# A change to a kernel

A Trainium2 kernel in raw Bass. Each change is traced through the code before it is run; then its result is given, and at the end why.

## The inputs

From the reference program:

~~~python
kernel_name = 'mk_vit_tower_postln_d4_tok_img768_r4_233254'
~~~

The reference program's inputs, by name, type and shape:

~~~text
x: float32 [32, 3, 84, 84]
L0_tok_offset_w: float32 [512, 3, 16, 16]
L0_tok_offset_b: float32 [512]
L0_tok_dconv_w: float32 [192, 3, 16, 16]
L0_tok_bn_gamma: float32 [192]
L0_tok_bn_beta: float32 [192]
L0_attn_Wq: float32 [192, 192]
L0_attn_Wkv: float32 [192, 192]
L0_attn_Wo_ctx: float32 [192, 192]
L0_attn_bo_ctx: float32 [192]
L0_attn_Wo_lat: float32 [192, 192]
L0_attn_bo_lat: float32 [192]
L0_attn_ln_g: float32 [16]
L0_attn_ln_b: float32 [16]
L0_ffn_Wg: float32 [192, 8]
L0_ffn_W1: float32 [8, 192, 1024]
L0_ffn_W2: float32 [8, 512, 192]
L1_attn_Wq: float32 [768, 192]
L1_attn_bq: float32 [768]
L1_attn_Wk: float32 [192, 192]
L1_attn_bk: float32 [192]
L1_attn_Wv: float32 [192, 192]
L1_attn_bv: float32 [192]
L1_attn_A: float32 [16, 16]
L1_attn_id_bias: float32 [48, 16]
L1_attn_sink_scalars: float32 [48, 1, 1]
L1_attn_v_nulls: float32 [4, 192]
L1_attn_Wo: float32 [4, 192, 192]
L1_attn_bo: float32 [4, 192]
L1_ffn_Wg: float32 [8, 192]
L1_ffn_bg: float32 [8]
L1_ffn_Wqkv: float32 [576, 192]
L1_ffn_bqkv: float32 [576]
L1_ffn_Wproj: float32 [192, 192]
L1_ffn_bproj: float32 [192]
L1_ffn_A: float32 [8, 16, 192]
L1_ffn_ba: float32 [8, 16]
L1_ffn_Bm: float32 [8, 576, 16]
L1_ffn_bb: float32 [8, 576]
L2_attn_qkv_w: float32 [576, 192]
L2_attn_proj_w: float32 [192, 192]
L2_attn_proj_b: float32 [192]
L2_ffn_gate_weight: float32 [16, 192]
L2_ffn_Wg: float32 [16, 768, 192]
L2_ffn_Wu: float32 [16, 768, 192]
L2_ffn_Wd: float32 [16, 192, 768]
L2_ffn_Ws_g: float32 [384, 192]
L2_ffn_Ws_u: float32 [384, 192]
L2_ffn_Ws_d: float32 [192, 384]
L3_attn_Wq: float32 [192, 192]
L3_attn_bq: float32 [192]
L3_attn_Wk: float32 [192, 192]
L3_attn_bk: float32 [192]
L3_attn_Wv: float32 [192, 192]
L3_attn_bv: float32 [192]
L3_attn_Wp: float32 [192, 192]
L3_attn_bp: float32 [192]
L3_ffn_W_qkv: float32 [576, 192]
L3_ffn_b_qkv: float32 [576]
L3_ffn_W_gate: float32 [8, 192]
L3_ffn_b_gate: float32 [8]
L3_ffn_A: float32 [8, 16, 192]
L3_ffn_B_lora: float32 [8, 576, 16]
L3_ffn_W_proj: float32 [192, 192]
L3_ffn_b_proj: float32 [192]
~~~

## The kernel

This version passes the check below. Parts that the changes do not touch are left out, as marked.

~~~python
from contextlib import ExitStack, contextmanager
import numpy as np
import concourse.bass as bass
from concourse import mybir
F32 = mybir.dt.float32
U32 = mybir.dt.uint32
TO_INTEGER = 1.5 * 2 ** 23
ALU = mybir.AluOpType
ACT = mybir.ActivationFunctionType
AX_X = mybir.AxisListType.X
IMAGES, TOKENS, DIM = 32, 25, 192
HEADS, HEAD_DIM = 12, 16
QUAD = 32
IMG_PER_TILE = 4
P = QUAD * IMG_PER_TILE
TILES = IMAGES // IMG_PER_TILE
# ... lines 17 to 22 left out
class Tower:
    def __init__(self, nc, ctx, ins):
        self.nc, self.ctx, self.ins = nc, ctx, ins
# ... lines 26 to 37 left out
    def sb(self, name, shape):
        return self.scope.enter_context(self.nc.sbuf_tensor(self.prefix + name, shape, F32))
# ... lines 40 to 49 left out
    def sem(self, name):
        s = self.nc.alloc_semaphore(name=self.prefix + name)
        self.sems.append(s)
        return s
# ... lines 54 to 93 left out
def rope_attention(tw, name, w, fetch):
# ... lines 95 to 115 left out
    with ExitStack() as ctx:
        def sb(nm, shape):
            return ctx.enter_context(nc.sbuf_tensor(name + nm, shape, F32))
        def pb(nm, shape):
            return ctx.enter_context(nc.psum_tensor(name + nm, shape, F32))
# ... lines 121 to 275 left out
        def _(dve):
# ... lines 277 to 282 left out
            for c, kind in enumerate(KINDS):
                mark = nc.vector.memset(outT[HALF:HALF + 1, :, c, 0, :, kind], 1.0)
            mark.then_inc(ones_ready, 1)
            def turn(f, b):
# ... lines 287 to 289 left out
                pair = lambda x: x.rearrange("p (s i n) -> p s i n", s=2, n=TOKENS)
                nc.vector.tensor_tensor(pair(parts[:, f % 2, b].rearrange("p s n -> p (s n)")), pair(bank_of[b][:, 0:2 * PAIR_TOKENS]),
# ... lines 292 to 362 left out
        def _(act):
# ... lines 364 to 388 left out
            def store_out(t):
# ... lines 390 to 393 left out
                for c, kind in enumerate(KINDS):
                    last = nc.scalar.copy(outT[0:HALF, t % 2, c, :, :, kind], ps_outT.rearrange("q (k j n) -> q k j n", k=HALVES, n=QUAD)[:, :, :, kind])
# ... lines 396 to 443 left out
def attention(tw, name, kind, w, given=None):
# ... lines 445 to 449 left out
    adapted, unit = kind == "adapted", kind == "unit"
# ... lines 451 to 464 left out
    with ExitStack() as ctx:
        def sb(nm, shape):
            return ctx.enter_context(nc.sbuf_tensor(name + nm, shape, F32))
        def pb(nm, shape):
            return ctx.enter_context(nc.psum_tensor(name + nm, shape, F32))
# ... lines 470 to 852 left out
def branch_attention(tw, name, w):
# ... lines 854 to 878 left out
    with ExitStack() as ctx:
        def sb(nm, shape):
            return ctx.enter_context(nc.sbuf_tensor(name + nm, shape, F32))
        def pb(nm, shape):
            return ctx.enter_context(nc.psum_tensor(name + nm, shape, F32))
# ... lines 884 to 1247 left out
            act.wait_ge(kappa_ready, 2)
            nc.scalar.activation(kappa[:], kappa[:], ACT.Silu, scale=gate_scale).then_inc(kappa_ready, 1)
            for b in range(-1, PAIRS):
                f, s, t = b + 1, 2 * b, 2 * b + 2
                back, ahead = b >= 0, f < PAIRS
                if back:
                    nc.scalar.preload_act_table_set("natural_log_exp_and_others")
                    soften(s)
                if ahead:
                    store_values(t)
                if back:
                    soften(s + 1)
                if ahead:
                    store_values(t + 1)
                if back:
                    gate(s)
                    gate(s + 1)
                if back:
                    store_out(s)
                    store_out(s + 1)
                if f + 1 < PAIRS:
                    store_tokens(f + 1)
        @block.gpsimd
        def _(pool):
            nc.gpsimd.memset(wq[HALF:P], 0.0).then_inc(wq_cleared, 1)
            pool.wait_ge(wq_cleared, 1)
            nc.gpsimd.memset(kT[:], 0.0).then_inc(cleared, 1)
            nc.gpsimd.memset(outT[:], 0.0).then_inc(cleared, 1)
            pool.wait_ge(sink_scaled, 1)
            flat = sink_rows[:].rearrange("p g a d -> p (g a d)")
            nc.gpsimd.tensor_copy(v_heads[:].rearrange("p z j g a d -> p (z j) (g a d)"),
                                  flat.unsqueeze(1).to_broadcast([P, 4 * IMG_PER_TILE, GROUPS * OUT_COLS])).then_inc(sinks_ready, 1)
            def scale_keys(t):
                z, half = t % 2, HEAD_DIM // 2
                pool.wait_ge(k_var, t + 1)
                nc.gpsimd.tensor_tensor(k_norm[:, z], k_norm[:, z], tw.minus_half[:].to_broadcast([P, HEADS]), ALU.pow).then_inc(k_rstd, 1)
                pool.wait_ge(k_rstd, t + 1)
                if t >= 2:
                    pool.wait_ge(kT_in_psum, t - 1)
                spread = lambda n: k_norm[:, z].unsqueeze(2).to_broadcast([P, HEADS, n])
                nc.gpsimd.tensor_tensor(k_tok[:, z, :, 0, :], k_flat[:, z], spread(HEAD_DIM), ALU.mult)
                nc.gpsimd.tensor_tensor(k_tok[:, z, :, 1, 0:half], k_flat[:, z, :, half:], spread(half), ALU.mult)
                nc.gpsimd.tensor_tensor(k_tok[:, z, :, 1, half:], k_flat[:, z, :, 0:half], spread(half), ALU.mult).then_inc(k_scaled, 1)
            for t in range(TILES):
                scale_keys(t)
PATCH = 16
GRID = 5
TILE_TOKENS = IMG_PER_TILE * TOKENS
KPOINTS = PATCH * PATCH
KHALVES = KPOINTS // P
CHANNELS = 3
IMAGE = 84
MARGIN = 2
WINDOW = PATCH + 2 * MARGIN
HALF_COLS = PATCH // KHALVES
WINDOW_X = HALF_COLS + 2 * MARGIN
COVER_Y = -(-IMAGE // WINDOW)
COVER_X = -(-IMAGE // WINDOW_X)
PADDED = MARGIN + max(COVER_Y * WINDOW, COVER_X * WINDOW_X)
SLABS = CHANNELS * KPOINTS // P
ROWS_Y = IMG_PER_TILE * WINDOW
SAMPLE_BUFFERS = 4
COPIES = 4
# ... lines 1311 to 1328 stand in the diff
        return B + t + 1
    def tiles(eng, step):
        with eng.Fori(0, TILES // 2) as pair:
            step(2 * pair, 0, pair)
            step(2 * pair + 1, 1, pair)
    with tw.scratch(), nc.psum_tensor("ps_conv", [P, 2, 512], F32) as ps_conv, nc.psum_tensor("ps_turn", [P, 2, 512], F32) as ps_turn, nc.psum_tensor("ps_far", [1, 512], F32) as ps_far:
        extreme = tw.sb("far_extreme", [TILE_TOKENS, 2, 2])
        outside = tw.sb("far_outside", [TILE_TOKENS, 2, 2])
# ... lines 1337 to 1343 stand in the diff
                src = ins["patchesT"].rearrange("(s q) (t n) -> t q s n", q=P, n=TILE_TOKENS)
                def step(t, p, pair):
                    sp.wait_ge(s["conv_in_psum"], n(t) - 2)
# ... lines 1347 to 1357 stand in the diff
                    pe.wait_ge(loaded[p], 16 * (pair + 1))
                    pe.wait_ge(s["biased"], n(t) - 2)
                    for c in range(SLABS):
                        mm = nc.tensor.matmul(ps_conv[0:TILE_TOKENS, p, :], patches[:, p, c, :], w["offset_w"][:, c, :], start=(c == 0), stop=(c == SLABS - 1))
                    mm.then_inc(s["conv_in_psum"], 1)
                def turn(t, p):
                    pe.wait_ge(s["pos"], n(t))
                    pe.wait_ge(s["posT"], n(t) - 2)
                    for h in range(KHALVES):
                        mm = nc.tensor.transpose(ps_turn[:, p, h * TILE_TOKENS:(h + 1) * TILE_TOKENS], pos[:, p, 1, h * P:(h + 1) * P],
                                                 tw.identity[0:TILE_TOKENS, 0:TILE_TOKENS])
                    mm.then_inc(s["turned"], 1)
                convolve(0, 0, 0)
                with pe.Fori(0, TILES // 2 - 1) as pair:
                    convolve(2 * pair + 1, 1, pair)
                    turn(2 * pair, 0)
                    convolve(2 * pair + 2, 0, pair + 1)
                    turn(2 * pair + 1, 1)
                convolve(TILES - 1, 1, TILES // 2 - 1)
                turn(TILES - 2, 0)
                turn(TILES - 1, 1)
                pe.wait_ge(joined, 1)
                nc.tensor.transpose(ps_far[:, 0:TILE_TOKENS], any_row[:], tw.identity[0:TILE_TOKENS, 0:TILE_TOKENS]).then_inc(far_turned, 1)
            @block.vector
            def _(dve):
                for x in names:
                    dve.sem_inc(s[x], B)
                def step(t, p, pair):
                    both = lambda x: x.rearrange("n a k -> n (a k)")
                    dve.wait_ge(s["conv_in_psum"], n(t))
                    dve.wait_ge(s["turned"], n(t) - 2)
                    nc.vector.tensor_tensor(both(pos[:, p]), ps_conv[0:TILE_TOKENS, p, :], w["offset_b"][0:TILE_TOKENS, :], ALU.add).then_inc(s["biased"], 1)
                    dve.wait_ge(s["biased"], n(t))
                    nc.vector.tensor_tensor(both(pos[:, p]), both(pos[:, p]), w["base"][:], ALU.add).then_inc(s["pos"], 1)
                    dve.wait_ge(s["pos"], n(t))
                    dve.wait_ge(s["rel_saved"], n(t) - 2)
                    for h in range(KHALVES):
                        half = slice(h * P, (h + 1) * P)
                        x = nc.vector.tensor_scalar(rel[:, p, 1, half], pos[:, p, 1, half], w["origin"][:, 1 + h:2 + h], None, ALU.subtract)
                    x.then_inc(s["rel_x"], 1)
                    nc.vector.tensor_scalar(rel[:, p, 0, :], pos[:, p, 0, :], w["origin"][:, 0:1], None, ALU.subtract).then_inc(s["rel_y"], 1)
                    nc.vector.tensor_copy(k.pos_y[:, t, :], pos[:, p, 0, :])
                    dve.wait_ge(s["rel_y"], n(t))
                    nc.vector.tensor_reduce(k.range[:, 0, t, :], rel[:, p], AX_X, ALU.min)
                    nc.vector.tensor_reduce(k.range[:, 1, t, :], rel[:, p], AX_X, ALU.max).then_inc(s["range"], 1)
                tiles(dve, step)
                dve.wait_ge(s["range"], n(TILES - 1))
                nc.vector.tensor_reduce(extreme[:, 0], k.range[:, 0].rearrange("n t a -> n a t"), AX_X, ALU.min).then_inc(reduced, 1)
                nc.vector.tensor_reduce(extreme[:, 1], k.range[:, 1].rearrange("n t a -> n a t"), AX_X, ALU.max).then_inc(reduced, 1)
                dve.wait_ge(reduced, 2)
                nc.vector.tensor_scalar(outside[:, 0], extreme[:, 0], 0.0, None, ALU.is_lt).then_inc(compared, 1)
                nc.vector.tensor_scalar(outside[:, 1, 0:1], extreme[:, 1, 0:1], float(WINDOW - 1), None, ALU.is_gt).then_inc(compared, 1)
                nc.vector.tensor_scalar(outside[:, 1, 1:2], extreme[:, 1, 1:2], float(WINDOW_X - 1), None, ALU.is_gt).then_inc(compared, 1)
                dve.wait_ge(compared, 3)
                nc.vector.tensor_reduce(any_row[:], outside[:].rearrange("n a b -> n (a b)"), AX_X, ALU.max).then_inc(joined, 1)
                dve.wait_ge(far_turned, 1)
                nc.vector.tensor_reduce(k.far[:], ps_far[:, 0:TILE_TOKENS], AX_X, ALU.max).then_inc(far_known, 1)
                dve.wait_ge(far_known, 1)
            @block.scalar
            def _(act):
                def step(t, p, pair):
                    act.wait_ge(s["turned"], n(t))
                    nc.scalar.copy(k.pos_xT[:, :, t, :], ps_turn[:, p, 0:KHALVES * TILE_TOKENS].rearrange("q (h n) -> q h n", h=KHALVES)).then_inc(s["posT"], 1)
                    act.wait_ge(s["rel_y"], n(t))
                    for j in range(IMG_PER_TILE):
                        own = rel[TOKENS * j:TOKENS * (j + 1), p, 0, :].unsqueeze(1).to_broadcast([TOKENS, COPIES, KPOINTS])
                        act.dma_start(k.rel_d[0].rearrange("t j r n c -> t j n r c")[t][j], own).then_inc(saved[p], 16)
                tiles(act, step)
            @block.gpsimd
            def _(pool):
                def step(t, p, pair):
                    pool.wait_ge(s["range"], n(t))
                    pool.wait_ge(saved[p], 16 * IMG_PER_TILE * (pair + 1))
# ... lines 1431 to 1445 stand in the diff
    B = BUFFERS
    def one_pass(eng, step, first, wy, wx):
        with eng.Fori(0, GRID) as ho:
            with eng.Fori(0, TILES // BUFFERS) as group:
                for p in range(BUFFERS):
                    step(first + ho * TILES + BUFFERS * group + p, ho, BUFFERS * group + p, p, wy, wx)
    def near_or_far(eng, step, before_far=None, at_end=None, near_pass=None):
        far = eng.value_load(k.far[0:1, 0:1], min_val=0, max_val=1)
        with eng.If(far == 0):
            near_pass() if near_pass else one_pass(eng, lambda *a: step(NEAR, *a), 0, 0, 0)
            if at_end:
                at_end(NEAR, GRID * TILES)
        with eng.Else():
            if before_far:
                before_far()
            with eng.Fori(0, COVER_Y) as wy:
                with eng.Fori(0, COVER_X) as wx:
                    one_pass(eng, lambda *a: step(FAR, *a), (wy * COVER_X + wx) * (GRID * TILES), wy, wx)
            if at_end:
                at_end(FAR, COVER_Y * COVER_X * GRID * TILES)
    def all_loaded(eng, kind, what, i, p):
        each = 16 * (IMG_PER_TILE if what == "pixels" and kind == FAR else 1)
        eng.wait_ge(loads[kind][what][p], each // BUFFERS * (i - p + BUFFERS))
    with tw.scratch():
        hat_y, strip = k.hat_y, k.strip
        window = strip[:, :, :, :, 0:WINDOW_X]
        hat_x = tw.sb("hat_x", [P, BUFFERS, SLOTS * IMG_PER_TILE, WINDOW_X])
        product = tw.sb("product", [P, 2, SLOTS * cols])
        part = tw.sb("part", [P, KHALVES, CHANNELS, GRID * IMG_PER_TILE])
        moved_places = product[0:TILE_TOKENS].rearrange("q b n -> q (b n)")[:, 0:TILES * KPOINTS].rearrange("q (t n) -> q t n", t=TILES)
        with nc.psum_tensor("ps_rows", [P, 2, 4, 512], F32) as ps, nc.Block() as block:
            @block.sync
            def _(sp):
# ... lines 1479 to 1503 stand in the diff
                            for r in range(COPIES):
                                sp.dma_start(k.rel_d[1 + wy].rearrange("t j r n c -> j r n t c")[j][r], moved_places[TOKENS * j:TOKENS * (j + 1)]).then_inc(saved, 16)
                    sp.wait_ge(saved, 16 * COVER_Y * IMG_PER_TILE * COPIES)
                near_or_far(sp, step, store_places, near_pass=near_pass)
            @block.scalar
            def _(act):
                def step(kind, i, ho, t, p, wy, wx):
                    n, s = B + i + 1, sems[kind]
                    all_loaded(act, kind, "places", i, p)
                    y = hat_y[0:ROWS_Y, p].rearrange("q w c -> q (w c)")
                    nc.scalar.activation(y, y, ACT.Abs, bias=w["minus_row"][0:ROWS_Y, :]).then_inc(s["hat_y_abs"], 1)
                    act.wait_ge(s["hat_x_sub"], n)
                    x = hat_x[:, p].rearrange("q w x -> q (w x)")
                    nc.scalar.activation(x, x, ACT.Abs).then_inc(s["hat_x_abs"], 1)
                    act.wait_ge(s["hat_y_abs"], n)
                    nc.scalar.activation(y, y, ACT.Relu, scale=-1.0, bias=1.0).then_inc(s["hat_y"], 1)
                near_or_far(act, step)
            @block.gpsimd
            def _(pool):
                def step(kind, i, ho, t, p, wy, wx):
                    n, s = B + i + 1, sems[kind]
                    pool.wait_ge(s["multiplied"], n - BUFFERS)
                    for h in range(KHALVES):
                        shape = [P, GRID, IMG_PER_TILE, WINDOW_X]
                        places = k.pos_xT[:, h, t, :].rearrange("q (j g) -> q g j", j=IMG_PER_TILE)[:, bass.ds(ho * GRID, GRID), :]
                        grid = w["window_x"][:, h].unsqueeze(2) if kind == NEAR else w["cover_x"][:, wx, :].unsqueeze(1).unsqueeze(1)
                        x = nc.gpsimd.tensor_tensor(hat_x[:, p, h * GRID * IMG_PER_TILE:(h + 1) * GRID * IMG_PER_TILE, :].rearrange("q (g j) x -> q g j x", j=IMG_PER_TILE), places.unsqueeze(3).to_broadcast(shape),
                                                    grid.to_broadcast(shape), ALU.subtract)
                    x.then_inc(s["hat_x_sub"], 1)
                    finish(kind, n - 1, (p - 1) % BUFFERS)
                def finish(kind, n, p):
                    s = sems[kind]
                    pool.wait_ge(s["hat_x_abs"], n)
                    pool.sem_inc(s["hat_x_taken"], 1)
                    x = hat_x[:, p].rearrange("q w x -> q (w x)")
                    nc.gpsimd.tensor_scalar(x, x, 1.0, 1.0, ALU.min, ALU.subtract).then_inc(s["hat_x"], 1)
                nc.gpsimd.memset(hat_x[:, BUFFERS - 1], 1.0).then_inc(last_cleared, 1)
                pool.wait_ge(last_cleared, 1)
                near_or_far(pool, step, at_end=lambda kind, steps: finish(kind, B + steps, BUFFERS - 1))
            @block.tensor
            def _(pe):
                def step(kind, i, ho, t, p, wy, wx):
                    n, s = B + i + 1, sems[kind]
                    pe.wait_ge(s["hat_y"], n)
                    all_loaded(pe, kind, "pixels", i, p)
                    pe.wait_ge(s["multiplied"], n - 2)
                    for h in range(KHALVES):
                        for g in range(GRID):
                            bank, at = divmod(h * GRID + g, PER_BANK)
                            left = PATCH * g + HALF_COLS * h
                            rhs = strip[:, p, :, :, left:left + WINDOW_X] if kind == NEAR else window[:, p]
                            mm = nc.tensor.matmul(ps[:, p % 2, bank, at * cols:(at + 1) * cols], hat_y[:, p, g, h * P:(h + 1) * P], rhs.rearrange("q j c x -> q (j c) x"), start=True, stop=True)
                    mm.then_inc(s["rows_in_psum"], 1)
                near_or_far(pe, step)
            @block.vector
            def _(dve):
                for s in sems.values():
                    for x in names:
                        dve.sem_inc(s[x], B)
                def move_places():
                    nc.vector.memset(k.samples[:], 0.0).then_inc(cleared, 1)
                    dve.wait_ge(cleared, 1)
                    for wy in range(COVER_Y):
                        if wy:
                            dve.wait_ge(saved, 16 * wy * IMG_PER_TILE * COPIES)
                        nc.vector.tensor_scalar(moved_places, k.pos_y[:], float(WINDOW * wy), None, ALU.subtract).then_inc(moved, 1)
                    dve.wait_ge(saved, 16 * COVER_Y * IMG_PER_TILE * COPIES)
                def step(kind, i, ho, t, p, wy, wx):
                    n, s = B + i + 1, sems[kind]
                    dve.wait_ge(s["hat_x"], n + 1)
                    dve.wait_ge(s["rows_in_psum"], n)
                    dve.wait_ge(s["summed"], n - 2)
                    full = SLOTS // PER_BANK
                    for banks, slots in ((slice(0, full), slice(0, full * PER_BANK)), (slice(full, full + 1), slice(full * PER_BANK, SLOTS))):
                        n_banks, used = banks.stop - banks.start, (slots.stop - slots.start) // (banks.stop - banks.start)
                        split = lambda x: x.rearrange("q (b w c x) -> q b w c x", b=n_banks, c=CHANNELS, x=WINDOW_X)
                        weights = hat_x[:, p, slots.start * IMG_PER_TILE:slots.stop * IMG_PER_TILE].rearrange("q (b w) x -> q b w x", b=n_banks).unsqueeze(3)
                        last = nc.vector.tensor_tensor(split(product[:, p % 2, slots.start * cols:slots.stop * cols]),
                                                       ps[:, p % 2, banks, 0:used * cols].rearrange("q b (w c x) -> q b w c x", c=CHANNELS, x=WINDOW_X),
                                                       weights.to_broadcast([P, n_banks, used * IMG_PER_TILE, CHANNELS, WINDOW_X]), ALU.mult)
                    last.then_inc(s["multiplied"], 1)
                    dve.wait_ge(s["multiplied"], n)
                    into = k.samples[:, :, :, bass.ds((ho * TILES + t) * IMG_PER_TILE * GRID, IMG_PER_TILE * GRID)]
                    by_window = product[:, p % 2].rearrange("q (h w c x) -> q h w c x", h=KHALVES, c=CHANNELS, x=WINDOW_X)
                    if kind == NEAR:
                        nc.vector.tensor_reduce(into.rearrange("q h c w -> q h w c"), by_window, AX_X, ALU.add, negate=True).then_inc(s["summed"], 1)
                    else:
                        nc.vector.tensor_reduce(part[:].rearrange("q h c w -> q h w c"), by_window, AX_X, ALU.add, negate=True).then_inc(s["summed"], 1)
                        dve.wait_ge(s["summed"], n)
                        nc.vector.tensor_tensor(into, into, part[:], ALU.add).then_inc(s["added"], 1)
                near_or_far(dve, step, move_places)
def project_and_norm(tw, k, w, load_late):
# ... lines 1596 to 1599 left out
    with tw.scratch(), ExitStack() as ctx:
# ... lines 1601 to 1607 left out
        with nc.Block() as block:
            @block.sync
            def _(sp):
                load_late(sp)
            @block.gpsimd
            def _(pool):
                nc.gpsimd.memset(yT[:], 0.0).then_inc(s["cleared"], 1)
                nc.gpsimd.memset(tw.mean[:], 0.0)
                nc.gpsimd.memset(tw.rstd[:], 1.0)
            @block.tensor
            def _(pe):
                for o in range(HALVES):
                    for half in range(2):
                        i = 0
                        for c in range(CHANNELS):
                            for h in range(KHALVES):
                                rhs = k.samples[:, h, c, half * half_cols:(half + 1) * half_cols]
                                mm = nc.tensor.matmul(ps[:, o, half, 0:half_cols], w["dconv"][:, c, h, o * HALF:(o + 1) * HALF], rhs,
                                                      start=(i == 0), stop=(i == CHANNELS * KHALVES - 1))
                                i += 1
                        mm.then_inc(s["product_in_psum"], 1)
                for t in range(TILES):
                    pe.wait_ge(s["activated"], HALVES)
                    if t >= 2:
                        pe.wait_ge(s["y_ready"], t - 1)
                    for o in range(HALVES):
                        mm = nc.tensor.transpose(ps_y[:, t % 2, o * HALF:(o + 1) * HALF], yT[:, o, 4 * t:4 * t + 4, :], tw.identity[0:HALF, 0:HALF])
                    mm.then_inc(s["turned"], 1)
            @block.vector
            def _(dve):
                for o in range(HALVES):
                    for half in range(2):
                        dve.wait_ge(s["product_in_psum"], 2 * o + half + 1)
                        nc.vector.bn_stats(stats[:, o, half, :], ps[:, o, half, 0:half_cols]).then_inc(s["stats"], 1)
                dve.wait_ge(s["stats"], 4)
                for o in range(HALVES):
                    nc.vector.bn_aggr(moments[:, o, :], stats[:, o].rearrange("q a b -> q (a b)")).then_inc(s["aggregated"], 1)
                dve.wait_ge(s["rooted"], 1)
                nc.vector.reciprocal(rstd[:], rstd[:]).then_inc(s["inverted"], 1)
                dve.wait_ge(s["inverted"], 1)
                for o in range(HALVES):
                    nc.vector.tensor_scalar(normed[:, o, :].rearrange("q (a b j w) -> q a b w j", a=2, j=IMG_PER_TILE, w=GRID),
                                            ps[:, o, :, 0:half_cols].rearrange("q a (b w j) -> q a b w j", j=IMG_PER_TILE, w=GRID), moments[:, o, 0:1], rstd[:, o, :],
                                            ALU.subtract, ALU.mult).then_inc(s["normed"], 1)
                for t in range(TILES):
                    dve.wait_ge(s["turned"], t + 1)
                    nc.vector.tensor_copy(tw.y[:, t, :], ps_y[:, t % 2, 0:DIM]).then_inc(s["y_ready"], 1)
            @block.scalar
            def _(act):
                act.wait_ge(s["aggregated"], HALVES)
                nc.scalar.activation(rstd[:], moments[:, :, 1:2], ACT.Sqrt, bias=tw.eps[0:HALF, :]).then_inc(s["rooted"], 1)
                act.wait_ge(s["cleared"], 1)
                for o in range(HALVES):
                    act.wait_ge(s["normed"], o + 1)
                    nc.scalar.activation(yT[:, o, :, 0:TOKENS].rearrange("q i (h w) -> q h i w", h=GRID),
                                         normed[:, o, :].rearrange("q (h i w) -> q h i w", h=GRID, w=GRID), ACT.Gelu,
                                         scale=w["gamma"][:, o:o + 1], bias=w["beta"][:, o:o + 1]).then_inc(s["activated"], 1)
class Tokenizer:
    def __init__(self, tw):
        self.pos_y = tw.sb("pos_y", [TILE_TOKENS, TILES, KPOINTS])
        self.pos_xT = tw.sb("pos_xT", [P, KHALVES, TILES, TILE_TOKENS])
        self.far = tw.scope.enter_context(tw.nc.sbuf_tensor("far", [1, 1], mybir.dt.int32))
        self.range = tw.sb("range", [TILE_TOKENS, 2, TILES, 2])
# ... lines 1671 to 1677 stand in the diff
    offsets(tw, k, w, load_rest)
    sample(tw, k, w)
    project_and_norm(tw, k, w, load_late)
def front(tw, m, name, wg, experts, pair=True, fetch=None):
    nc = tw.nc
    s = {k: tw.sem("front_" + k) for k in "normed hT_in_psum hT_ready gated logits_ready".split()}
    with nc.psum_tensor(name + "ps_hT", [HALF, 2, 512], F32) as ps_hT, \
            nc.psum_tensor(name + "ps_gate", [P, 512], F32) as ps_gate, nc.Block() as block:
        logits = ps_gate[:, 0:TILES * experts].rearrange("p (t e) -> p t e", t=TILES)
        if fetch is not None:
            block.sync(fetch)
        @block.vector
        def _(dve):
            for t in range(TILES):
                nc.vector.tensor_scalar(m.h[:, t, :], tw.y[:, t, :], tw.mean[:, t, :], tw.rstd[:, t, :],
                                        ALU.subtract, ALU.mult).then_inc(s["normed"], 1)
            dve.wait_ge(s["gated"], TILES)
            nc.vector.tensor_copy(m.logits[:, :, 0:experts], logits).then_inc(s["logits_ready"], 1)
            dve.wait_ge(s["logits_ready"], 1)
            if pair:
                dve.wait_ge(m.const, 1)
        @block.gpsimd
        def _(pool):
            if pair:
                nc.gpsimd.iota(m.countdown[:], [[-1, 8]], base=8, channel_multiplier=0, allow_small_or_imprecise_dtypes=True).then_inc(m.const, 1)
        @block.tensor
        def _(pe):
            def turn(t):
                pe.wait_ge(s["normed"], t + 1)
                if t >= 2:
                    pe.wait_ge(s["hT_ready"], t - 1)
                for k in range(HALVES):
                    mm = nc.tensor.transpose(ps_hT[:, t % 2, k * P:(k + 1) * P], m.h[:, t, k * HALF:(k + 1) * HALF], tw.identity[:])
                mm.then_inc(s["hT_in_psum"], 1)
            turn(0)
            for t in range(TILES):
                if t + 1 < TILES:
                    turn(t + 1)
                pe.wait_ge(s["hT_ready"], t + 1)
                for k in range(HALVES):
                    mm = nc.tensor.matmul(logits[:, t, :], m.hT[0:HALF, k, t, :], wg[:, k, 0:experts], start=(k == 0), stop=(k == 1))
                mm.then_inc(s["gated"], 1)
        @block.scalar
        def _(act):
            for t in range(TILES):
                act.wait_ge(s["hT_in_psum"], t + 1)
                nc.scalar.copy(m.hT[0:HALF, :, t, :], ps_hT[:, t % 2, 0:HALVES * P].rearrange("q (k n) -> q k n", n=P)).then_inc(s["hT_ready"], 1)
class TokenBuffers:
    def __init__(self, tw):
        self.h = tw.sb("h_all", [P, TILES, DIM])
        self.hT = tw.sb("hT_all", [HALF + 8, HALVES, TILES, P])
        self.logits = tw.sb("logits", [P, TILES, 16])
        self.step, self.steps = tw.sem("routing_step"), 0
class PairBuffers(TokenBuffers):
    def __init__(self, tw):
        super().__init__(tw)
        sb = tw.sb
        self.score = sb("score", [P, TILES, 8])
        self.rest = sb("rest", [P, TILES, 8])
        self.cand = sb("cand", [P, TILES, 8])
        self.best = sb("best", [P, 2, TILES, 1])
        self.first = sb("first", [P, TILES, 1])
        self.total = sb("total", [P, TILES, 1])
# ... lines 1741 to 1748 left out
class Chain:
    def __init__(self, eng, m):
        self.eng, self.m = eng, m
    def __call__(self, ins):
        ins.then_inc(self.m.step, 1)
        self.m.steps += 1
        self.eng.wait_ge(self.m.step, self.m.steps)
# ... lines 1756 to 1790 left out
def spread_gate(tw, m, name, biased):
# ... lines 1792 to 1794 left out
    with nc.sbuf_tensor(name + "_wide", [P, TILES, 8, RANK], F32) as wide, nc.psum_tensor(name + "_ps_spread", [P, 2, 512], F32) as ps, \
# ... lines 1796 to 1816 left out
class PairLists:
    def __init__(self, tw, capacity):
        nc = tw.nc
        scope = tw.scope.enter_context
        dram = lambda nm, shape: nc.dram_tensor(tw.prefix + nm, shape, F32, kind="Internal").ap()
# ... lines 1822 to 1876 left out
def experts_by_pair(tw, m, name, lists, weights, capacity):
# ... lines 1878 to 1882 left out
    s = {k: tw.sem(name + "_" + k) for k in names}
# ... lines 1884 to 1887 left out
    step = tw.sem(name + "_step")
    with ExitStack() as ctx:
        def sb(nm, shape):
            return ctx.enter_context(nc.sbuf_tensor(name + nm, shape, F32))
        def pb(nm):
            return ctx.enter_context(nc.psum_tensor(name + nm, [P, 2, 512], F32))
# ... lines 1894 to 1993 left out
        def _(dve):
            done = 0
            def after(ins):
                nonlocal done
                ins.then_inc(step, 1)
                done += 1
                dve.wait_ge(step, done)
# ... lines 2001 to 2074 left out
class Choice:
    def __init__(self, tw, name, capacity):
# ... lines 2077 to 2088 left out
        self.h_rows = nc.dram_tensor(tw.prefix + "h_rows", (TILES * P, DIM), F32, kind="Internal").ap()
        self.y_rows = nc.dram_tensor(tw.prefix + "y_rows", (TILES * P, DIM), F32, kind="Internal").ap()
        self.h_saved = tw.sem("choice_h_saved")
def experts_by_row(tw, name, choice, weights, capacity):
# ... lines 2093 to 2098 left out
    s = {k: tw.sem(name + "_" + k) for k in names}
    gathered = [tw.sem(f"{name}_gathered{e}") for e in range(n_exp)]
    y_loaded = [tw.sem(f"{name}_y_loaded{c}") for c in range(4)]
    with ExitStack() as ctx:
        def sb(nm, shape):
            return ctx.enter_context(nc.sbuf_tensor(name + nm, shape, F32))
        def pb(nm):
            return ctx.enter_context(nc.psum_tensor(name + nm, [P, 2, 512], F32))
# ... lines 2107 to 2236 left out
    s = {k: tw.sem(name + "_" + k) for k in names}
# ... lines 2238 to 2333 left out
def build(nc, ins, out):
    with ExitStack() as ctx:
        tw = Tower(nc, ctx, ins)
# ... lines 2337 to 2350 left out
        def stage_0(tw):
# ... lines 2352 to 2356 left out
            w = {"offset_w": bring("offset_w", ins["offset_wT"].rearrange("(s q) n -> q s n", q=P), [P, SLABS, 2 * KPOINTS]),
                 "offset_b": bring("offset_b", ins["offset_b"].rearrange("(o n) -> o n", o=1).to_broadcast([P, 2 * KPOINTS]), [P, 2 * KPOINTS]),
                 "base": bring("base", ins["base"], [TILE_TOKENS, 2 * KPOINTS]), "origin": bring("origin", ins["origin"], [TILE_TOKENS, 1 + KHALVES]),
                 "minus_row": bring("minus_row", ins["minus_row"], [P, 1]),
                 "window_x": bring("window_x", ins["window_x"], [P, KHALVES, GRID, WINDOW_X]), "cover_x": bring("cover_x", ins["cover_x"], [P, COVER_X, WINDOW_X]),
# ... lines 2362 to 2395 left out
        def stage_6(tw):
            m = TokenBuffers(tw)
            front(tw, m, "L2_ffn", w6[0], 16, pair=False)
# ... lines 2399 to 2494 left out
def layout(x):
# ... lines 2496 to 2498 left out
    p = x[:, :, :GRID * PATCH, :GRID * PATCH].reshape(IMAGES, CHANNELS, GRID, PATCH, GRID, PATCH)
    o["patchesT"] = p.transpose(1, 3, 5, 0, 2, 4).reshape(CHANNELS * KPOINTS, IMAGES * TOKENS)
    o["offset_wT"] = a["L0_tok_offset_w"].reshape(PATCH, PATCH, 2, -1).transpose(3, 2, 1, 0).reshape(-1, 2 * KPOINTS)
# ... lines 2502 to 2505 left out
    strips = np.zeros((GRID, TILES, IMG_PER_TILE, WINDOW, IMG_PER_TILE, CHANNELS, SPAN), x.dtype)
    for g in range(GRID):
        for j in range(IMG_PER_TILE):
            strips[g, :, j, :, j] = rows[:, j, PATCH * g:PATCH * g + WINDOW, :, :SPAN]
    o["strips"] = strips.reshape(GRID, TILES, ROWS_Y, IMG_PER_TILE, CHANNELS, SPAN)
    at = lambda i, size: slice(MARGIN + size * i, MARGIN + size * (i + 1))
    o["windows"] = np.stack([np.stack([rows[:, :, at(i, WINDOW), :, at(j, WINDOW_X)] for j in range(COVER_X)]) for i in range(COVER_Y)])
    o["dconv"] = a["L0_tok_dconv_w"].transpose(1, 3, 2, 0).reshape(CHANNELS, KHALVES, P, DIM).transpose(2, 0, 1, 3)
    o["gamma"], o["beta"] = a["L0_tok_bn_gamma"].reshape(HALVES, HALF).T, a["L0_tok_bn_beta"].reshape(HALVES, HALF).T
    g, k = np.arange(GRID), np.arange(PATCH)
    place = np.zeros((IMG_PER_TILE, GRID, GRID, 2, PATCH, PATCH), np.float32)
    place[:, :, :, 0] = (PATCH * g)[None, :, None, None, None] + k[None, None, None, None, :]
    place[:, :, :, 1] = (PATCH * g)[None, None, :, None, None] + k[None, None, None, :, None]
    o["base"] = place.reshape(TILE_TOKENS, 2 * KPOINTS)
    place = o["base"].reshape(TILE_TOKENS, 2, KHALVES, P)
    o["origin"] = np.concatenate([place[:, 0, 0:1, 0], place[:, 1, :, 0]], 1) - MARGIN
    o["minus_row"] = -(np.arange(P) % WINDOW).astype(np.float32)[:, None]
# ... lines 2523 to 2591 left out
    for _ in range(2, HEAD_DIM + 1):
# ... lines 2593 to 2631 left out
def kernel(**inputs):
# ... lines 2633 to 2636 left out
    ins = {k: nc.dram_tensor("in_" + k, v.shape, mybir.dt.from_np(v.dtype), kind="ExternalInput").ap() for k, v in arrays.items()}
    out = nc.dram_tensor("result", (IMAGES, TOKENS, DIM), F32, kind="ExternalOutput").ap()
# ... lines 2639 to 2641 left out
~~~

## The check

Each version is built for the chip and then run in the instruction-level simulator with its race detector on. The run must end, and the outputs must be finite and agree with the reference within bounds. A version can fail by a data race, a semaphore race, a deadlock, NaN or inf, wrong values, a read of memory that it has not written, or a refusal by the build. The simulator fills memory that was never written with NaN and refuses most reads of bytes that still belong to an earlier tile. The race detector takes semaphore waits and drains, with what follows from them, as order. Queue order serves between TensorE's matmuls and transposes, except in the row-tile case below; on another engine it does not order a compute instruction's write after an earlier compute instruction's read, whatever the distance. It also counts as data races, when nothing orders them, two engines on one PSUM bank and 32-partition quadrant, reads included; two matmuls from different row tiles of one tiling mode into one bank and quadrant; and two Pool instructions in which different Q7 cores both read or both write the same 16 partitions, the cores being counted from each operand's start partition. A wait on an engine's compute instruction covers its earlier compute instructions. Most reads of SBUF or PSUM bytes last written under another tensor's name are refused, padding included.

## Change 1, to the kernel above

~~~diff
--- before.py
+++ after.py
@@ -1311,18 +1311,13 @@
 SPAN = PATCH * (GRID - 1) + HALF_COLS + WINDOW_X
 SLOTS = KHALVES * GRID
 PER_BANK = 512 // (IMG_PER_TILE * CHANNELS * WINDOW_X)
-def load_step(sp, k, ins, ho, t, p):
-    places = k.rel_d[0].rearrange("t j r (h w) c -> t h (j r) (w c)", h=GRID)[t][ho]
-    sp.dma_start(k.hat_y[0:ROWS_Y, p].rearrange("q w c -> q (w c)"),
-                 places.unsqueeze(1).to_broadcast([IMG_PER_TILE * COPIES, WINDOW // COPIES, GRID * KPOINTS])).then_inc(k.loads["near"]["places"][p], 16)
-    sp.dma_start(k.strip[0:ROWS_Y, p], ins["strips"][ho][t]).then_inc(k.loads["near"]["pixels"][p], 16)
 def offsets(tw, k, w, load_rest):
     nc, ins = tw.nc, tw.ins
     names = "patches_used conv_in_psum biased pos rel_y rel_x range turned posT rel_saved".split()
     s = {x: tw.sem("offsets_" + x) for x in names}
     loaded = [tw.sem(f"offsets_patches_loaded_{p}") for p in range(2)]
-    saved = [tw.sem(f"offsets_rel_saved_{p}") for p in range(2)]
-    strip_cleared, hat_y_cleared = tw.sem("strip_cleared"), tw.sem("hat_y_cleared")
+    saved = k.rel_landed
+    strip_cleared = tw.sem("strip_cleared")
     reduced, compared, joined, far_turned, far_known = (tw.sem("far_" + x) for x in ("reduced", "compared", "joined", "turned", "known"))
     B = 2
     def n(t):
@@ -1337,7 +1332,7 @@
         any_row = tw.sb("far_any_row", [TILE_TOKENS, 1])
         patches = tw.sb("patches", [P, 2, SLABS, TILE_TOKENS])
         pos = tw.sb("pos", [TILE_TOKENS, 2, 2, KPOINTS])
-        rel = tw.sb("rel", [TILE_TOKENS, 2, 2, KPOINTS])
+        rel = k.rel
         with nc.Block() as block:
             @block.sync
             def _(sp):
@@ -1347,11 +1342,6 @@
                     sp.dma_start(patches[:, p], src[t]).then_inc(loaded[p], 16)
                 tiles(sp, step)
                 load_rest(sp)
-                sp.wait_ge(strip_cleared, 1)
-                sp.wait_ge(hat_y_cleared, 1)
-                sp.wait_ge(s["rel_saved"], n(SAMPLE_BUFFERS - 1))
-                for p in range(SAMPLE_BUFFERS):
-                    load_step(sp, k, ins, 0, p, p)
             @block.tensor
             def _(pe):
                 def convolve(t, p, pair):
@@ -1431,15 +1421,18 @@
                     pool.sem_inc(s["rel_saved"], 1)
                 nc.gpsimd.memset(k.strip[:], 0.0).then_inc(strip_cleared, 1)
                 pool.wait_ge(strip_cleared, 1)
-                nc.gpsimd.memset(k.hat_y[ROWS_Y // QUAD * QUAD:P], 0.0).then_inc(hat_y_cleared, 1)
-                tiles(pool, step)
+                nc.gpsimd.memset(k.hat_y[ROWS_Y // QUAD * QUAD:P], 0.0)
+                with pool.Fori(0, TILES // 2 - 1) as pair:
+                    step(2 * pair, 0, pair)
+                    step(2 * pair + 1, 1, pair)
+                pool.wait_ge(s["range"], n(TILES - 1))
 def sample(tw, k, w):
     nc, ins = tw.nc, tw.ins
     names = "hat_y_abs hat_y hat_x_sub hat_x_abs hat_x_taken hat_x rows_in_psum multiplied summed added".split()
     NEAR, FAR = "near", "far"
     BUFFERS = SAMPLE_BUFFERS
     sems = {kind: {x: tw.sem(f"{kind}_{x}") for x in names} for kind in (NEAR, FAR)}
-    loads = k.loads
+    loads = {kind: {x: [tw.sem(f"{kind}_{x}_loaded_{p}") for p in range(BUFFERS)] for x in ("places", "pixels")} for kind in (NEAR, FAR)}
     moved, saved, cleared = tw.sem("places_moved"), tw.sem("places_saved"), tw.sem("samples_cleared")
     last_cleared = tw.sem("last_hat_x_cleared")
     cols = IMG_PER_TILE * CHANNELS * WINDOW_X
@@ -1479,25 +1472,29 @@
                 def step(kind, i, ho, t, p, wy, wx):
                     n = B + i + 1
                     sp.wait_ge(sems[kind]["rows_in_psum"], n - BUFFERS)
+                    version = 0 if kind == NEAR else wy + 1
+                    places = k.rel_d[version].rearrange("t j r (h w) c -> t h (j r) (w c)", h=GRID)[t][ho]
+                    sp.dma_start(hat_y[0:ROWS_Y, p].rearrange("q w c -> q (w c)"),
+                                 places.unsqueeze(1).to_broadcast([IMG_PER_TILE * COPIES, WINDOW // COPIES, GRID * KPOINTS])).then_inc(loads[kind]["places"][p], 16)
                     if kind == NEAR:
-                        load_step(sp, k, ins, ho, t, p)
-                        return
-                    places = k.rel_d[wy + 1].rearrange("t j r (h w) c -> t h (j r) (w c)", h=GRID)[t][ho]
-                    sp.dma_start(hat_y[0:ROWS_Y, p].rearrange("q w c -> q (w c)"),
-                                 places.unsqueeze(1).to_broadcast([IMG_PER_TILE * COPIES, WINDOW // COPIES, GRID * KPOINTS])).then_inc(loads[FAR]["places"][p], 16)
-                    for j in range(IMG_PER_TILE):
-                        sp.dma_start(window[WINDOW * j:WINDOW * (j + 1), p, j], ins["windows"][wy][wx][t][j]).then_inc(loads[FAR]["pixels"][p], 16)
+                        sp.dma_start(strip[0:ROWS_Y, p], ins["strips"][ho][t]).then_inc(loads[kind]["pixels"][p], 16)
+                    else:
+                        for j in range(IMG_PER_TILE):
+                            sp.dma_start(window[WINDOW * j:WINDOW * (j + 1), p, j], ins["windows"][wy][wx][t][j]).then_inc(loads[kind]["pixels"][p], 16)
+                def all_landed():
+                    for p in range(2):
+                        sp.wait_ge(k.rel_landed[p], 16 * IMG_PER_TILE * (TILES // 2))
                 def near_pass():
-                    for t in range(BUFFERS, TILES):
+                    for t in range(TILES):
+                        if t == BUFFERS:
+                            all_landed()
                         step(NEAR, t, 0, t, t % BUFFERS, 0, 0)
                     with sp.Fori(1, GRID) as ho:
                         with sp.Fori(0, TILES // BUFFERS) as group:
                             for p in range(BUFFERS):
                                 step(NEAR, ho * TILES + BUFFERS * group + p, ho, BUFFERS * group + p, p, 0, 0)
                 def store_places():
-                    for p in range(BUFFERS):
-                        for what in ("places", "pixels"):
-                            sp.wait_ge(loads[NEAR][what][p], 16)
+                    all_landed()
                     for wy in range(COVER_Y):
                         sp.wait_ge(moved, wy + 1)
                         for j in range(IMG_PER_TILE):
@@ -1671,7 +1668,8 @@
         self.hat_y = tw.sb("hat_y", [P, SAMPLE_BUFFERS, GRID, KPOINTS])
         self.strip = tw.sb("strip", [P, SAMPLE_BUFFERS, IMG_PER_TILE, CHANNELS, SPAN])
         self.samples = tw.sb("samples", [P, KHALVES, CHANNELS, IMAGES * TOKENS])
-        self.loads = {kind: {x: [tw.sem(f"{kind}_{x}_loaded_{p}") for p in range(SAMPLE_BUFFERS)] for x in ("places", "pixels")} for kind in ("near", "far")}
+        self.rel = tw.sb("rel", [TILE_TOKENS, 2, 2, KPOINTS])
+        self.rel_landed = [tw.sem(f"rel_landed_{p}") for p in range(2)]
         self.rel_d = tw.nc.dram_tensor("places_y", (1 + COVER_Y, TILES, IMG_PER_TILE, COPIES, TOKENS, KPOINTS), F32, kind="Internal").ap()
 def tokenizer(tw, w, load_rest, load_late):
     k = Tokenizer(tw)
~~~

### Trace

1. The hunks, in order.
 - `load_step` goes. `offsets` now takes `saved = k.rel_landed` and drops `hat_y_cleared`.
 - `rel` becomes `k.rel`, no longer a scratch tensor.
 - The SP tail of `offsets` goes: three waits and four near loads into `hat_y` and `strip`.
 - On Pool, the `hat_y` memset loses its increment, the loop covers 3 pairs instead of 4, and a wait on `range` follows.
 - `loads` moves from `k` to `sample`.
 - SP `step` issues both kinds of load. `all_landed` waits for 256 on both `rel_landed`. `near_pass` begins at t=0.
 - `Tokenizer` gains `rel` and `rel_landed` and loses `loads`.

2. Pool in `offsets`. `TILES` is 8, so `Fori(0, 3)` covers tiles 0 to 5. Each step waits `range >= n(t)` and `saved[p] >= 64 * (pair + 1)`, then does `sem_inc(rel_saved, 1)`. Do later `rel_saved` waits starve? With B=2, n(t)=t+3. DVE at t=0 needs 1 and has 2. At t=3 it needs 4, which is B plus two increments. At t=7 it needs `n(7) - 2` = 8, which is B plus six. Six increments are made. The removed SP wait was the only other printed waiter. No starvation.

3. Can `saved[p]` be satisfied by the wrong DMA's increments? The Trainium skill's DMA page warns that two DMAs in flight on one semaphore can fill each other's count. For p=0, the last Pool wait is 192, after tile 4. Tile 6's DMAs follow `rel_y` of tile 6, whose `rel` writes follow DVE's wait for `rel_saved >= 7`. The fifth increment, made after Pool's wait for 192, is what provides that 7. So tile 6's increments cannot mix with that wait. For p=1, tile 7 needs `rel_saved >= 8`, which follows the wait on tile 5. The final 256 is the full total of 4 tiles x 4 DMAs x 16, so only the complete set reaches it. The counts are exact.

4. Tiles 6 and 7 may still be reading `rel` when the block ends. Who may overwrite `rel`? It is now allocated by `Tokenizer` outside `tw.scratch()`, so `hat_x`, `product` and `part` in `sample` cannot take its bytes. No printed line writes `k.rel` after `offsets`. DVE's slot writes for tiles 6 and 7 wait for tiles 4 and 5 to land. SP reaches 256 on both semaphores in the near and the far branch, inside the block of `sample`, so the reads finish before that block is left and before the tensor can be freed.

5. Near loads against stores to `rel_d[0]`. The places load at t=0 to 3 comes before `all_landed`. Pool waited for tiles 0 to 5 in the previous block, so tiles 0 to 3 are covered if the block end joins the engines. Evidence for such a join exists in the passing version: in the near branch, DVE's last two `summed` increments in `sample` meet no waiter (DVE waits at most `n - 2` there), yet PE in `project_and_norm` reads `k.samples` with no wait before it. That passing check needs DVE's completed writes ordered at the block boundary. The loads at t=4 to 7 come after `if t == BUFFERS: all_landed()`, on the same SP queue and behind a wait executed before issue. Tiles 6 and 7 are therefore landed. The loops for `ho` 1 to 4 follow the same wait.

6. The `hat_y` memset on partitions 64 to 127 overlaps the SP load into 0 to 79, and it now has no semaphore. Could it still be running? Pool's later instructions in the block are waits and `sem_inc`, which prove no completion. The later write comes from the next block, however, and the boundary of step 5 orders completed engine work there, since the unwaited `k.samples` sums depend on the same thing. The old semaphore was needed because SP loaded within the same block. The same holds for `strip`: its memset is additionally waited by Pool through `strip_cleared`. PE uses `hat_y[:, p, g, ...]` on all 128 partitions; rows 80 to 127 come from the memset and 0 to 79 from the DMA, both under the same tensor name.

7. Scratch in `offsets`: `pos`, `patches` and `extreme` are freed while the DMAs are in flight. Do those DMAs read them? The source is `own = rel[...]` only. `patches` loads were consumed by PE through `loaded`. Nothing in flight touches the freed tensors. The `range` wait of 10 on Pool is reached when DVE finishes tile 7, and for that DVE needs from Pool only the six increments made before this wait (step 2), so there is no cycle.

8. SP `step` now runs at i=0 with Python integers. Is the target negative? `B = BUFFERS` gives B=4 in `sample`, so n=5 and `n - BUFFERS` = 1. At t=3 it is 4. DVE adds B=4 to every semaphore first, so t=0 to 3 pass. Can PE's increments meet those waits instead? PE's first increment needs `multiplied >= 3`, and DVE raises `multiplied` after `rows_in_psum` in the order of `names`; only DVE's addition can open them. At t=4 the target is 5, reached by PE's first step.

9. Does PE's first step need anything behind that? It needs `hat_y >= 5` and `pixels` at `4 * (0 - 0 + 4)` = 16, both from the t=0 load. ACT waits `places` at 16 and Pool's `hat_x_sub`, none of which depend on SP beyond t=0. At i=4 the target is 32, from the second load of slot 0. At i=39, p=3 the target is 160, which is ten loads of slot 3: t=3 and 7 for each of five `ho`. The counts agree.

10. Slot reuse: the load at t=4 rewrites `hat_y[.., 0]` after `rows_in_psum >= 5`. The matmul increment follows `hat_y` (ACT's in-place writes) and PE's reads, and both previous loads of the slot were waited for. No overlap is left, and no near load shares its semaphore with another unwaited one.

11. Far branch. `store_places` calls `all_landed` before its writes to `rel_d[1 + wy]`. The removed near waits go with removed near loads, so nothing waits for 16 that never comes. In `step`, `version = wy + 1`, where `wy` may be a loop value, as the old expression was. `each` is 64 for pixels, matching four window DMAs.

12. Names and space. `hat_y`, `strip` and `window` are bound before the block; `loads` is bound before `all_loaded`. No printed line still uses `k.loads` or `load_step`. `rel` adds 2 x 2 x 256 x 4 = 4096 bytes per partition to the `sample` and `project_and_norm` phases. The printed sample tensors are `hat_y` 20480, `strip` 16128, `samples` 19200, `pos_y` 8192, `pos_xT` 6400, `hat_x` 7680, `product` 11520 and `part` 480, about 90 KB, far under the roughly 208 KiB usable. The remaining weights are left out, so the total cannot be formed. The semaphore count falls by one.

13. Weighing. No counting fault, missing wait or lost producer appears. The riskiest new access is the read of `rel_d[0]` for tiles 6 and 7 while their stores may be in flight; `if t == BUFFERS: all_landed()` closes it. The remaining dependence is on the block boundary for the unsignalled memset, supported by the `k.samples` evidence, plus the unseen part of the space total. The forecast is a pass.

Verdict before the run: it passes the check (chance of passing: 88 in 100).

### Result

The version passed the check.

## Why change 1 passed

A near version failed with a data race:

~~~text
RaceCondition: Single-core race (core 0)
WRITE(stage0_product) without proper synchronization with prior op READ(stage0_rel) that updates stage0_rel_landed_0 to 208, but this WRITE only waited on stage0_rel_landed_0 >= 192. The prior op is SDMA packets on HWDGE queue of Activation (qActDynamicHW) engines 0,1,2,3,4 (#24 on engine 0).
[cut]
~~~

From that version to this one:

~~~diff
--- before.py
+++ after.py
@@ -1333,5 +1333,5 @@
         patches = tw.sb("patches", [P, 2, SLABS, TILE_TOKENS])
         pos = tw.sb("pos", [TILE_TOKENS, 2, 2, KPOINTS])
-        rel = tw.sb("rel", [TILE_TOKENS, 2, 2, KPOINTS])
+        rel = k.rel
         with nc.Block() as block:
             @block.sync
@@ -1669,4 +1669,5 @@
         self.strip = tw.sb("strip", [P, SAMPLE_BUFFERS, IMG_PER_TILE, CHANNELS, SPAN])
         self.samples = tw.sb("samples", [P, KHALVES, CHANNELS, IMAGES * TOKENS])
+        self.rel = tw.sb("rel", [TILE_TOKENS, 2, 2, KPOINTS])
         self.rel_landed = [tw.sem(f"rel_landed_{p}") for p in range(2)]
         self.rel_d = tw.nc.dram_tensor("places_y", (1 + COVER_Y, TILES, IMG_PER_TILE, COPIES, TOKENS, KPOINTS), F32, kind="Internal").ap()
~~~

The easiest place to break was the source of the last stores. `act.dma_start(..., own)` reads `rel` for tiles 6 and 7, but Pool now stops at tiles 4 and 5, with `16 * IMG_PER_TILE * 3` = 192 on each semaphore, and the block of `offsets` can end with those reads in flight. In the near version `rel` came from `tw.sb` inside `tw.scratch()`, and `sample` takes `product` from a later scratch. The message names exactly that: a write of `stage0_product` against a DMA read of `stage0_rel` that raises `stage0_rel_landed_0` to 208, which is 192 + 16, the first store of tile 6, with only `>= 192` waited for. Which `product` write it was is cut; the first multiply in the near pass or `moved_places` in the far pass are the likely ones.

The line that keeps it right is `self.rel = tw.sb("rel", ...)` in `Tokenizer`, with `rel = k.rel`: no tensor of `sample` can take those bytes. `all_landed()` separately orders the stores before SP reads tiles 4 to 7 of `rel_d[0]`. It does not hold back DVE's first product.

The deciding rule, from the message and the code: against another engine's write, an SBUF source stays in use until a wait or a drain, or what follows from them, shows its DMA's read complete; the end of a block did not supply this for ACT's stores.

On a chip. No chip run of this version is shown, and a pass in the simulator leaves that open.

The trace in hindsight. The forecast was right. Step 4 decided it: `rel`, outside `tw.scratch()`, cannot be overlaid, and both branches reach 256. That is the near version's fault exactly. Step 13 ranks the `rel_d[0]` read as riskiest, while the near run shows the source bytes of `rel` were the sharper risk, already closed in step 4.

Steps 5 and 6 rest on the block end ordering engine work, which is inferred from `k.samples`, since the block code is not printed; the pass settles this for the checker, for the unsignalled `hat_y` memset too. Step 12's space total could not be formed, as the weights are left out; the build settles it.

To carry over. When the last waits on a DMA are moved past the end of a block or scratch scope, check the source tensor's lifetime as well as the destination's readers: every engine that may write the reused bytes must be ordered after the DMA's read of the source, as a wait for its full completion count gives, or the source must live outside that scope.
